# A change to a kernel

A Trainium2 kernel in raw Bass. Each change is traced through the code before it is run; then its result is given, and at the end why.

## The inputs

From the reference program:

~~~python
kernel_name = 'mk_xattn_ffn_d2_seqx_r4_0efcf5'
~~~

The reference program's inputs, by name, type and shape:

~~~text
x: float32 [4, 1024, 256]
ctx_512: float32 [4, 77, 128]
L0_xattn_Wq: float32 [256, 256]
L0_xattn_bq: float32 [256]
L0_xattn_Wk: float32 [128, 256]
L0_xattn_bk: float32 [256]
L0_xattn_Wv: float32 [128, 256]
L0_xattn_bv: float32 [256]
L0_xattn_Wo: float32 [256, 256]
L0_xattn_bo: float32 [256]
L0_ffn_wg: float32 [256, 8]
L0_ffn_w1: float32 [8, 256, 512]
L0_ffn_w3: float32 [8, 256, 512]
L0_ffn_w2: float32 [8, 512, 256]
L1_xattn_Wq: float32 [256, 256]
L1_xattn_Wkv: float32 [512, 128]
L1_xattn_Wo: float32 [256, 256]
L1_ffn_router_W: float32 [256, 15]
L1_ffn_router_b: float32 [15]
L1_ffn_sW1: float32 [256, 256]
L1_ffn_sb1: float32 [256]
L1_ffn_sW2: float32 [256, 256]
L1_ffn_sb2: float32 [256]
L1_ffn_eW1: float32 [15, 256, 256]
L1_ffn_eb1: float32 [15, 256]
L1_ffn_eW2: float32 [15, 256, 256]
L1_ffn_eb2: float32 [15, 256]
~~~

## The kernel

This version passes the check below. Parts that the changes do not touch are left out, as marked.

~~~python
from contextlib import ExitStack
from dataclasses import dataclass
from typing import Callable
import concourse.bass as bass
from concourse import mybir
ALU = mybir.AluOpType
ACT = mybir.ActivationFunctionType
F32 = mybir.dt.float32
F32R = mybir.dt.float32r
I32 = mybir.dt.int32
AX_X = mybir.AxisListType.X
P = 128
# ... lines 13 to 17 left out
NG = TOK // GN
GB = SEQ // GN
DC = D // P
# ... lines 21 to 25 left out
E1, TOP, HID1 = 15, 3, 256
BLK = P
NBLK = (TOP * TOK + E1 * (BLK - 1)) // BLK
REC, REG = D + 3 * TOP, TOK + BLK
# ... lines 30 to 33 left out
class Signal:
    def __init__(self, sem, events, by=1, after=None):
        self.sem, self.by, self.n = sem, by, 0
        self.events = list(events)
        start = after.last if after else 0
# ... lines 39 to 42 left out
    def inc(self, *event):
        assert self.events[self.n] == event, (self.events[self.n], event)
        self.n += 1
        return self.sem, self.by
# ... lines 47 to 55 left out
def grid(*counts):
    out = [()]
    for n in counts:
        out = [e + (i,) for e in out for i in (range(n) if isinstance(n, int) else n)]
    return out
def build(nc, A, out):
    ctx = ExitStack()
    def signal(name, events, by=1, after=None):
        sem = after.sem if after else ctx.enter_context(nc.semaphore("s_" + name))
        return Signal(sem, events, by, after)
    def landing(name, events, after=None):
        return signal(name, events, 16, after)
# ... lines 68 to 75 left out
    with ctx:
# ... lines 77 to 82 left out
        plane_d = nc.dram_tensor("plane_scratch", (TOP * TOK, D), F32, kind="Internal").ap()
# ... lines 84 to 90 left out
        x_io = [landing(f"x_io{g}", [("load",), ("acc",), ("reload",)] + grid(("plane",), TOP) + [("out",)]) for g in range(NG)]
        LAST = (NG - 2, NG - 1)
        PHASES = ("attn0", "gate", "swiglu", "attn1", "router")
        phase_end = ctx.enter_context(nc.semaphore("s_phase_end"))
# ... lines 95 to 98 left out
        for q in range(4):
            ln_out.append(signal(f"ln_out{q}", grid(range(1 - q % 2, NG), GT), after=ln_out[q - 2] if q > 1 else None))
# ... lines 101 to 127 left out
        def end_of(eng, name):
            eng.drain().then_inc(phase_end, 1)
            after(eng, name)
        def after(eng, name):
# ... lines 132 to 180 left out
        def attention(L, phase, wq_d, wk_d, wv_d, wo_d, biased, behind):
# ... lines 182 to 208 left out
                on = sb(st, n + "on", [P, GT, D])
# ... lines 210 to 223 left out
            def add(e, g, half):
                xt = x_sb[:, g * GT + 2 * half:g * GT + 2 * half + 2, :]
                e.wait_ge(*a_y(L, g, half))
                if biased:
                    if g == 0 and half == 0:
                        e.wait_ge(*a_bias["bo"]())
                    e.tensor_tensor(y_sb[half][:], y_sb[half][:],
                                    bob[:].rearrange("p (o d) -> p o d", o=1).broadcast_to([P, 2, D]),
                                    ALU.add).then_inc(*(a_yb.inc(g, half) if g + 1 < NG else a_yb_end.inc(half)))
                    e.wait_ge(*(a_yb(g, half) if g + 1 < NG else a_yb_end(half)))
                e.tensor_tensor(xt, y_sb[half][:], xt, ALU.add).then_inc(
                    *(a_x.inc(L, g, half) if g + 1 < NG else a_x_end.inc(L, half)))
            def pe(e):
                def turn(g, c):
                    if g > 0:
                        e.wait_ge(*a_q_lo(L, g - 1, 1 - c))
                        e.wait_ge(*ln_out[q_ln](g, GT - 1))
                    if g >= 4 and c == 1:
                        e.wait_ge(*a_y(L, g - 4, 1))
                    for j in range(GT):
                        if g == 0 and c == 0:
                            e.wait_ge(*ln_first(q_ln, j))
                        m = e.transpose(bank[c][:, j * P:(j + 1) * P], xn[:, j, c * P:(c + 1) * P], ident[:, :])
                    m.then_inc(*a_xT_p.inc(L, g, c))
# ... lines 248 to 377 left out
                for c in range(DC):
                    turn(0, c)
# ... lines 380 to 387 left out
                for g in range(-1, NG + 1):
                    for i in range(4 * GT):
# ... lines 390 to 411 left out
                        if g + 2 < NG and i in (8, 9):
                            turn(g + 2, i - 8)
# ... lines 414 to 438 left out
            def act(e):
                def apply(g, js):
                    e.wait_ge(*a_shift(L, g))
                    e.wait_ge(*a_xT_p(L, g - 1, DC - 1))
                    for j in js:
                        e.activation(xn[:, j, :], x_sb[:, g * GT + j, :], ACT.Identity, bias=shift[:, g % 2, j:j + 1],
                                     scale=ln[2][:, g % 2, 1, j:j + 1]).then_inc(*ln_out[q_ln].inc(g, j))
                def turned(g, c):
                    e.wait_ge(*a_xT_p(L, g, c))
                    if g > 0:
                        e.wait_ge(*a_q_p(L, g - 1, DC - 1))
                    e.activation(xT_hi[:, c, :], bank[c][:, :], ACT.Copy).then_inc(*a_xT_hi.inc(L, g, c))
# ... lines 451 to 492 left out
                for c in range(DC):
                    turned(0, c)
# ... lines 495 to 517 left out
                apply(1, range(GT))
# ... lines 519 to 523 left out
                for g in range(-1, NG + 1):
                    for s in range(NCK):
                        if s == 0:
                            if 2 <= g + 2 < NG:
                                apply(g + 2, (0, 1))
# ... lines 529 to 534 left out
                        if s == 0:
                            if 2 <= g + 2 < NG:
                                apply(g + 2, (2, 3))
# ... lines 538 to 543 left out
                        if s in (2, 3) and g + 2 < NG:
                            turned(g + 2, s - 2)
# ... lines 546 to 562 left out
                if L == 1:
                    tail.apply(e, 0)
# ... lines 565 to 568 left out
            def dve(e):
                def turned(g, c):
                    e.wait_ge(*a_xT_hi(L, g, c))
                    e.tensor_tensor(xT_lo[:, c, :], bank[c][:, :], f(xT_hi[:, c, :]), ALU.subtract).then_inc(
                        *a_xT_lo.inc(L, g, c))
# ... lines 574 to 623 left out
                def norm(g, part):
                    if part == 0:
                        e.wait_ge(*x_io[g]("load" if L == 0 else "reload"))
# ... lines 627 to 645 left out
                for part in range(2):
                    turned(0, part)
# ... lines 648 to 666 left out
                for g in range(-1, NG + 1):
                    for i in range(4 * GT):
# ... lines 669 to 691 left out
                        if g + 2 < NG and i in (10, 11):
                            turned(g + 2, i - 10)
# ... lines 694 to 716 left out
            def pool(e):
# ... lines 718 to 746 left out
                if L == 0:
                    e.memset(ident[:, :], 0.0).then_inc(*const.inc("zero"))
                    e.wait_ge(*const("zero"))
                    e.affine_select(out=ident[:, :], in_=ident[:, :], compare_op=ALU.not_equal, fill=1.0, base=0,
# ... lines 751 to 754 left out
                if L == 0:
# ... lines 756 to 758 left out
                    e.affine_select(out=head[:], in_=head[:], compare_op=ALU.is_ge, fill=0.0, base=0,
                                    pattern=[[-DH, HC]], channel_multiplier=1).then_inc(*a_mask.inc("head_from"))
                    e.wait_ge(*a_mask("head_from"))
                    e.affine_select(out=head[:], in_=head[:], compare_op=ALU.is_ge, fill=0.0, base=DH - 1,
# ... lines 763 to 765 left out
                    e.affine_select(out=mask[:, 0:1], in_=mask[:, 0:1], compare_op=ALU.is_ge, fill=0.0, base=KV - 1,
                                    pattern=[[0, 1]], channel_multiplier=-1).then_inc(*a_mask.inc("mask_a"))
                    e.affine_select(out=mask[:, 1:2], in_=mask[:, 1:2], compare_op=ALU.is_ge, fill=0.0, base=-KV,
# ... lines 769 to 771 left out
                    e.affine_select(out=rest[:], in_=rest[:], compare_op=ALU.is_ge, fill=0.0, base=0,
                                    pattern=[[-32, 4]], channel_multiplier=1).then_inc(*a_mask.inc("rest_from"))
                    e.wait_ge(*a_mask("rest_from"))
                    e.affine_select(out=rest[:], in_=rest[:], compare_op=ALU.is_ge, fill=0.0, base=REST - 1,
# ... lines 776 to 800 left out
                for i in range(2):
                    for k, (at, end) in enumerate(((0, 1), (4, 7))):
                        for b in range(BATCH):
                            m = e.tensor_copy(vp[:, b, :, at:end, i, DH], mask[:, i:i + 1].rearrange(
                                "p (c r) -> p c r", c=1).broadcast_to([P, DC, end - at]))
# ... lines 806 to 833 left out
                for g in range(NG + 1):
                    if routed(g - 4):
                        send(g - 4, g, range(3))
                    for half in range(2):
                        if g > 1:
                            add(e, g - 2, half)
                        if routed(g - 4):
                            send(g - 4, g, range(3, 6) if half == 0 else range(6, GT * TOP))
# ... lines 842 to 847 left out
                if L == 1:
                    for i in range(GT * TOP):
# ... lines 850 to 854 left out
                else:
                    after(e, phase)
            def sp(e):
                def load_x(g):
                    ts = slice(g * GT, (g + 1) * GT)
                    if L == 0:
                        e.dma_start(x_sb[:, ts, :], x_in[:, ts, :]).then_inc(*x_io[g].inc("load"))
                    else:
                        e.dma_start(x_sb[:, ts, :], rows(acc_d)[:, ts, :]).then_inc(*x_io[g].inc("reload"))
# ... lines 864 to 1009 left out
        class Choice(Behind):
# ... lines 1011 to 1034 left out
            def sp_store(self, e, g):
                ts = slice(g * GT, (g + 1) * GT)
                e.wait_ge(*added(0, g, 1))
                e.dma_start(rows(acc_d)[:, ts, :], x_sb[:, ts, :]).then_inc(*x_io[g].inc("acc"))
# ... lines 1039 to 1044 left out
        g_sel = signal("g_sel", [("spread",), ("prT",), ("first",), ("none",)]
# ... lines 1046 to 1049 left out
        g_sel_p = signal("g_sel_p", [("turn",)] + grid(("count",), BITS)
                         + [("tot",), ("tot2",), ("score",), ("slot",)])
        def expert_choice(phase, score, slot, stage, wts):
# ... lines 1053 to 1071 left out
            def pe(e):
# ... lines 1073 to 1080 left out
                m.then_inc(*g_sel_p.inc("turn"))
# ... lines 1082 to 1110 left out
            def dve(e):
# ... lines 1112 to 1128 left out
                e.wait_ge(*g_sel_p("turn"))
# ... lines 1130 to 1133 left out
                e.memset(found[:], 0).then_inc(*g_sel.inc("none"))
                e.wait_ge(*g_sel("none"))
# ... lines 1136 to 1185 left out
            def pool(e):
# ... lines 1187 to 1190 left out
                e.affine_select(out=same[:], in_=same[:], compare_op=ALU.is_ge, fill=0.0, base=0,
                                pattern=[[-NCH, E0], [0, NCH]], channel_multiplier=1).then_inc(*g_const.inc("from"))
                e.wait_ge(*g_const("from"))
                e.affine_select(out=same[:], in_=same[:], compare_op=ALU.is_ge, fill=0.0, base=NCH - 1,
                                pattern=[[NCH, E0], [0, NCH]], channel_multiplier=-1).then_inc(*g_const.inc("to"))
                e.wait_ge(*g_const("to"))
                e.affine_select(out=before[:], in_=same[:], compare_op=ALU.is_gt, fill=0.0, base=0,
# ... lines 1198 to 1239 left out
        def experts_swiglu(phase, st, score, slot, stage, wts):
# ... lines 1241 to 1272 left out
            def pe(e):
# ... lines 1274 to 1286 left out
                def turn(i, c):
                    if i > 0:
                        e.wait_ge(*s_xT_lo(i - 1, c))
                    e.wait_ge(*s_xs(i, GT - 1))
                    for j in range(GT):
                        m = e.transpose(bank[c][:, j * P:(j + 1) * P], xs[:, j, c * P:(c + 1) * P], ident[:, :])
                    m.then_inc(*s_xT_p.inc(i, c))
                def hidden(i, m_):
                    x, (x_hi, x_lo) = i // NBE, xT[i % 2]
                    ws = slice(m_ * P, (m_ + 1) * P)
                    e.wait_ge(*s_xT_lo(i, DC - 1))
                    for k in range(2):
                        at = (i * HCH + m_) * 2 + k
                        if at >= 3:
                            li, lm, lk = (at - 3) // (2 * HCH), (at - 3) // 2 % HCH, (at - 3) % 2
                            e.wait_ge(*(s_h32 if lk else s_silu)(li, lm))
                        e.wait_ge(*s_w_lo(x, k))
                        for c in range(DC):
                            m = matmul3(e, bank[2 + at % 3][:, :], wview(x, k, 0)[:, c, ws], wview(x, k, 1)[:, c, ws],
                                        x_hi[:, c, :], x_lo[:, c, :], c == 0, c == DC - 1)
                        m.then_inc(*s_h_p.inc(i, m_, k))
                def output(i, j):
                    x, (h_hi, h_lo) = i // NBE, hT[i % 2]
                    ts = slice(j * P, (j + 1) * P)
                    w = bank[5 + j % 2]
                    if j >= 2:
                        e.wait_ge(*s_y(i, j - 2))
                    elif i > 0:
                        e.wait_ge(*s_y(i - 1, GT - 2 + j))
                    e.wait_ge(*s_h_lo(i, HCH - 1))
                    e.wait_ge(*s_w_lo(x, 2))
                    for c in range(HCH):
                        m = matmul3(e, w[:, 0:D], h_hi[:, c, ts], h_lo[:, c, ts], wview(x, 2, 0)[:, c, :],
                                    wview(x, 2, 1)[:, c, :], c == 0, c == HCH - 1)
                    m.then_inc(*s_y_p.inc(i, j))
# ... lines 1322 to 1324 left out
                for c in range(DC):
                    turn(0, c)
                for i in range(NB0 + 1):
                    for s in range(HCH):
                        if s in (1, 2) and i + 1 < NB0:
                            turn(i + 1, s - 1)
                        if i < NB0:
                            hidden(i, s)
                        if i > 0:
                            output(i - 1, s)
# ... lines 1335 to 1340 left out
            def act(e):
# ... lines 1342 to 1356 left out
                def turned(i, c):
                    e.wait_ge(*s_xT_p(i, c))
                    if i >= 2:
                        e.wait_ge(*s_h_p(i - 2, HCH - 1, 1))
                    e.activation(xT[i % 2][0][:, c, :], bank[c][:, :], ACT.Copy).then_inc(*s_xT_hi.inc(i, c))
                def hidden(i, m_):
                    at = i * HCH + m_
                    e.wait_ge(*s_h_p(i, m_, 0))
                    if at >= 2:
                        e.wait_ge(*s_h32((at - 2) // HCH, (at - 2) % HCH))
                    e.activation(silu[m_ % 2][:], bank[2 + 2 * at % 3][:, :], ACT.Silu).then_inc(*s_silu.inc(i, m_))
                    if m_ == 0 and i + 1 < NB0:
                        scaled(i + 1)
                    e.wait_ge(*s_h32(i, m_))
                    if i >= 2:
                        e.wait_ge(*s_y_p(i - 2, GT - 1))
                    e.activation(hT[i % 2][0][:, m_, :], h32[m_ % 2][:], ACT.Copy).then_inc(*s_h_hi.inc(i, m_))
                def output(i, j):
                    e.wait_ge(*s_y_p(i, j))
                    if i >= 2:
                        e.wait_ge(*y0_added[i % 2](i - 2, GT - 1))
                    e.activation(y_sb[i % 2][:, j, :], bank[5 + j % 2][:, 0:D], ACT.Copy).then_inc(*s_y.inc(i, j))
# ... lines 1379 to 1384 left out
                for c in range(DC):
                    turned(0, c)
                for i in range(NB0 + 1):
                    for s in range(HCH):
                        if s in (1, 2) and i + 1 < NB0:
                            turned(i + 1, s - 1)
                        if i < NB0:
                            hidden(i, s)
                        if i > 0:
                            output(i - 1, s)
# ... lines 1395 to 1399 left out
            def dve(e):
# ... lines 1401 to 1447 left out
                def turned(i, c):
                    e.wait_ge(*s_xT_hi(i, c))
                    e.tensor_tensor(xT[i % 2][1][:, c, :], bank[c][:, :], f(xT[i % 2][0][:, c, :]),
                                    ALU.subtract).then_inc(*s_xT_lo.inc(i, c))
# ... lines 1452 to 1455 left out
                def hidden(i, m_):
                    at = i * HCH + m_
                    e.wait_ge(*s_h_p(i, m_, 1))
                    e.wait_ge(*s_silu(i, m_))
                    if at >= 2:
                        e.wait_ge(*s_h_hi((at - 2) // HCH, (at - 2) % HCH))
                    e.tensor_tensor(h32[m_ % 2][:], silu[m_ % 2][:], bank[2 + (2 * at + 1) % 3][:, :],
                                    ALU.mult).then_inc(*s_h32.inc(i, m_))
                    e.wait_ge(*s_h_hi(i, m_))
                    e.tensor_tensor(hT[i % 2][1][:, m_, :], h32[m_ % 2][:], f(hT[i % 2][0][:, m_, :]),
                                    ALU.subtract).then_inc(*s_h_lo.inc(i, m_))
# ... lines 1467 to 1476 left out
                for c in range(DC):
                    turned(0, c)
                for i in range(NB0 + 1):
                    for s in range(HCH):
                        if s in (1, 2) and i + 1 < NB0:
                            turned(i + 1, s - 1)
                        if i < NB0:
                            hidden(i, s)
# ... lines 1485 to 1491 left out
            def pool(e):
# ... lines 1493 to 1503 left out
                def scatter(i):
                    x, half = divmod(i, NBE)
                    if i == 0:
                        for g in range(NG):
                            e.wait_ge(*x_io[g]("acc"))
# ... lines 1509 to 1530 left out
                after(e, phase)
# ... lines 1532 to 1559 left out
        N1, N2 = DC, HID1 // P
# ... lines 1561 to 1565 left out
        r_bias = signal("r_bias", [(k,) for k in ("blank", "hi", "lo", "and", "none", "row", "pick")])
        r_const = signal("r_const", [(k,) for k in ("all1", "experts", "base", "lower1", "lower", "start", "row", "zeros",
                                                    "none", "blocks")])
# ... lines 1569 to 1583 left out
        r_sent = [landing(f"r_sent{i}", grid([g for g in range(NG) if ROW_AT[g] == i], GT * TOP)) for i in range(3)]
        r_blank = [landing("r_blank0", [("nowhere",)] + grid(range(0, E1, 2))), landing("r_blank1", grid(range(1, E1, 2)))]
        r_total_p = signal("r_total_p", [()])
        r_block = signal("r_block", [(k,) for k in (
            "end", "pad", "pad_blocks", "blocks", "blocks_to", "left", "past", "expert", "past_left", "row", "row_block", "row_int",
            "expert_min", "expert_int", "pick")])
        class Route(Behind):
            xT_p, x32_done, logit_p = (signal("r_" + k, grid(NG, 2), after=a) for k, a in (
                ("xT_p", Choice.xT_p), ("x32", Choice.x32_done), ("logit_p", Choice.logit_p)))
            stats_done, var_done = (signal("r_" + k, grid(NG, m), after=a) for k, m, a in (
                ("stats", 2 * GT, Choice.stats_done), ("var", 2, Choice.var_done)))
            rstd_done, shift_done = (signal("r_" + k, grid(NG), after=a) for k, a in (
                ("rstd", Choice.rstd_done), ("shift", Choice.shift_done)))
            def __init__(self, st, rstd, shift):
# ... lines 1598 to 1606 left out
                self.tail = sb(st, n + "tail", [P, 2, GT, 3, TOP])
                self.index, self.gates8 = sb(st, n + "index", [P, GT, 8], mybir.dt.uint32), sb(st, n + "gates8", [P, GT, 8])
                self.pr, self.sel, self.place = (sb(st, n + k, [P, GT, E1]) for k in ("pr", "sel", "place"))
                self.chosen = sb(st, n + "chosen", [P, GT, TOP, E1])
                self.red, self.count = sb(st, n + "red", [P, 3, GT]), sb(st, n + "count", [P, 2, GT + 1, E1])
                self.slot_f, self.slot_i = sb(st, n + "slot_f", [P, GT, TOP]), sb(st, n + "slot_i", [P, 3, GT, TOP], I32)
                self.row_expert, self.row_n = sb(st, n + "row_expert", [P, 1]), sb(st, n + "row_n", [P, 1], I32)
            def sent(self, g):
                return r_sent[ROW_AT[g]](g, GT * TOP - 1)
# ... lines 1616 to 1624 left out
            def pe_ranks(self, e, g):
                e.wait_ge(*r_top(g, "count", GT - 2))
                if g == 0:
                    e.wait_ge(*r_const("lower"))
# ... lines 1629 to 1638 left out
            def act_behind(self, e, g):
                e.wait_ge(*r_top(g, "weight"))
                e.wait_ge(*r_place(g))
                e.activation(self.rec[ROW_AT[g]][:, :, D:REC], self.tail[:, g % 2, :, :, :].rearrange("p t a k -> p t (a k)"),
# ... lines 1643 to 1668 left out
            def dve_number(self, e, g):
                tail = self.tail[:, g % 2, :, :, :]
# ... lines 1671 to 1673 left out
                e.tensor_copy(tail[:, :, 0, :], self.index[:, :, 0:TOP]).then_inc(*r_top.inc(g, "number"))
                e.tensor_tensor(tail[:, :, 2, :], self.gates8[:, :, 0:TOP],
                                self.red[:, 2, :].rearrange("p (t o) -> p t o", o=1).broadcast_to([P, GT, TOP]),
                                ALU.mult).then_inc(*r_top.inc(g, "weight"))
                e.wait_ge(*r_top(g, "number"))
                if g == 0:
                    e.wait_ge(*r_const("start"))
                e.tensor_tensor(
                    self.chosen[:], tail[:, :, 0, :].rearrange("p t (k o) -> p t k o", o=1).broadcast_to([P, GT, TOP, E1]),
                    self.experts[:].rearrange("p (a b e) -> p a b e", a=1, b=1).broadcast_to([P, GT, TOP, E1]),
# ... lines 1684 to 1700 left out
            def dve_place(self, e, g):
# ... lines 1702 to 1705 left out
                e.tensor_tensor(self.chosen[:], self.chosen[:],
                                self.place[:].rearrange("p t (o e) -> p t o e", o=1).broadcast_to([P, GT, TOP, E1]),
# ... lines 1708 to 1725 left out
            def dve_bias(self, e):
# ... lines 1727 to 1735 left out
                e.wait_ge(*r_const("row"))
                e.tensor_scalar(row_n[:], row_n[:], NE - 1, None, ALU.bitwise_and).then_inc(*r_bias.inc("and"))
                e.memset(row_expert[:], -1.0).then_inc(*r_bias.inc("none"))
                e.wait_ge(*r_bias("none"))
# ... lines 1740 to 1743 left out
            def pool_consts(self, e):
                def iota(what, dst, pattern):
                    e.iota(dst, pattern, base=0, channel_multiplier=0, allow_small_or_imprecise_dtypes=True).then_inc(
                        *r_const.inc(what))
                e.memset(self.all1[:], 1.0).then_inc(*r_const.inc("all1"))
                iota("experts", self.experts[:], [[1, E1]])
                iota("base", self.base[:], [[0, GT], [REG, E1]])
                e.memset(self.lower[:], 1.0).then_inc(*r_const.inc("lower1"))
                e.wait_ge(*r_const("lower1"))
                e.affine_select(out=self.lower[:], in_=self.lower[:], compare_op=ALU.is_gt, fill=0.0, base=0,
                                pattern=[[1, P]], channel_multiplier=-1).then_inc(*r_const.inc("lower"))
                e.memset(self.count[:, 0, 0, :], 0.0).then_inc(*r_const.inc("start"))
                e.iota(self.row_n[:], [[0, 1]], base=0, channel_multiplier=1).then_inc(*r_const.inc("row"))
            def pool_root(self, e, g):
                if g >= 2:
                    e.wait_ge(*r_tail(g - 2))
                e.iota(self.tail[:, g % 2, :, 1, :], [[1, GT], [TOK, TOP]], base=g * GT - TOP * TOK, channel_multiplier=NT,
                       allow_small_or_imprecise_dtypes=True).then_inc(*r_place.inc(g))
                super().pool_root(e, g)
            def pool_send(self, e, g, i):
                j, k = divmod(i, TOP)
# ... lines 1765 to 1775 left out
        def router(phase, keep, room, blank, per, per_i, end_i):
            bias, pick, sw_hi, sw_lo, rstd, shift, expert_f, expert_i, row_i, w_hi, w_lo = keep
            past = room[:].rearrange("p c n -> p (c n)")[:, 0:NBLK * E1].rearrange("p (b e) -> p b e", e=E1)
            blocks, blkf = room[:, 3, 120:120 + NBLK], room[:, 3, 240:240 + 2 * NBLK].rearrange("p (k b) -> p k b", k=2)
            def pe(e):
                a, b = LAST
                e.wait_ge(*r_bias("pick"))
                e.wait_ge(*r_bias2())
                e.wait_ge(*r_sw(1))
                route.pe_turn(e, a, 0)
                tail.turn(e, 0)
                route.pe_logits(e, a, 0)
                route.pe_turn(e, a, 1)
                route.pe_logits(e, a, 1)
                for m_ in range(N2):
                    tail.hidden(e, 0, m_)
                route.pe_turn(e, b, 0)
                route.pe_logits(e, b, 0)
# ... lines 1794 to 1814 stand in the diff
                e.dma_start(slots_d[bass.ds(at, BLK), :], blank[:]).then_inc(*r_blank[x % 2].inc(x))
            def act(e):
                a, b = LAST
                route.act_turned(e, a, 0)
                for c in range(DC):
                    tail.turned(e, 0, c)
                route.act_turned(e, a, 1)
                route.act_apply(e, b)
                route.act_exponent(e, a)
                for m_ in range(N2):
                    tail.act_hidden(e, 0, m_)
# ... lines 1826 to 1844 stand in the diff
                def chosen(g):
                    route.dve_logit(e, g)
                    route.dve_sum(e, g)
                    route.dve_top(e, g, range(GT))
                    route.dve_number(e, g)
                    route.dve_count(e, g)
                for part in range(3):
                    route.dve_sums(e, NG - 1, part)
                for c in range(DC):
                    tail.low(e, 0, c)
                chosen(a)
                for m_ in range(N2):
# ... lines 1857 to 1863 stand in the diff
                    e.wait_ge(*r_block(k))
# ... lines 1865 to 1873 stand in the diff
                done("pad_blocks")
                e.tensor_copy(per[:, 0, :], per_i[:]).then_inc(*r_block.inc("blocks"))
                done("blocks")
                e.tensor_tensor_scan(per[:, 1, :], route.all1[:], per[:, 0, :], 0.0, ALU.mult, ALU.add).then_inc(
                    *r_block.inc("blocks_to"))
                e.tensor_scalar(per[:, 2, :], per[:, 0, :], float(-BLK), float(REG), ALU.mult, ALU.add).then_inc(
                    *r_block.inc("left"))
                done("left")
                e.wait_ge(*r_const("blocks"))
                e.tensor_tensor(past, blocks.rearrange("p (b o) -> p b o", o=1).broadcast_to([P, NBLK, E1]),
# ... lines 1884 to 1902 stand in the diff
                e.tensor_scalar(row_i[:], blkf[0:1, 0, :], float(E1 * REG), None, ALU.min).then_inc(
                    *r_block.inc("row_int"))
                e.tensor_scalar(blkf[:, 1, :], expert_f[:], float(E1 - 1), None, ALU.min).then_inc(
                    *r_block.inc("expert_min"))
                done("expert_min")
# ... lines 1908 to 1917 stand in the diff
                e.wait_ge(*r_const("zeros"))
                e.memset(blank[:, D:D + TOP], -1.0).then_inc(*r_const.inc("none"))
                e.iota(blocks, [[1, NBLK]], base=0, channel_multiplier=0, allow_small_or_imprecise_dtypes=True).then_inc(
                    *r_const.inc("blocks"))
                for g in LAST:
                    for i in range(GT * TOP):
                        route.pool_send(e, g, i)
                after(e, phase)
            def sp(e):
                e.wait_ge(*r_const("none"))
# ... lines 1928 to 1934 stand in the diff
                    load_weights(e, i)
                end_of(e, phase)
            return Phase(pe, act, dve, pool, sp)
        b_load = [landing(f"b_load{i}", grid(range(i, NU, XG), CB), a) for i, a in enumerate(a_qmax + [g_xn[0]])]
        b_xT_p, b_xT_hi, b_xT_lo = (signal("b_xT_" + k, grid(NU), after=a) for k, a in (
            ("p", s_xT_p), ("hi", s_xT_hi), ("lo", s_xT_lo)))
        b_h_p, b_h32 = signal("b_h_p", grid(NU), after=s_h_p), signal("b_h32", grid(NU), after=s_h32)
        b_hT_p, b_hT_hi, b_hT_lo = (signal("b_hT_" + k, grid(NU), after=a) for k, a in (
            ("p", s_silu), ("hi", s_h_hi), ("lo", s_h_lo)))
# ... lines 1944 to 1950 stand in the diff
                ("h_lo", (N2,)), ("y_p", (2,)), ("sum", (2,)))}
# ... lines 1952 to 1958 stand in the diff
                self.first, self.done, self.free = first, done, free
                self.x_bank, self.h_bank, self.y_bank = banks
                self.xn, self.x, self.h = xn, x, h
            def x_of(self, g):
                return self.x[(g - self.first) % len(self.x)]
            def h_of(self, g):
                return self.h[(g - self.first) % len(self.h)]
            def wait_free(self, e, what, *at):
                s = self.free[what](*at)
                if s:
                    e.wait_ge(*s)
            def turn(self, e, g):
                e.wait_ge(*self.done["xn"](g))
                for c in range(DC):
                    self.wait_free(e, "x", g, c)
                    for j in range(GT):
                        m = e.transpose(self.x_bank[c][:, j * P:(j + 1) * P], self.xn[:, j, c * P:(c + 1) * P], ident[:, :])
                    m.then_inc(*self.done["xT_p"].inc(g, c))
            def hidden(self, e, g, m_):
                x_hi, x_lo = self.x_of(g)
                ws, w = slice(m_ * P, (m_ + 1) * P), self.h_bank[m_][:, :]
                self.wait_free(e, "h", g, m_)
                e.wait_ge(*self.done["x_lo"](g, DC - 1))
                e.matmul(w, self.bias[:, 0, ws], self.pick[:, NBLK:].broadcast_to([P, GN]), start=True, stop=False)
                for c in range(N1):
                    m = matmul3(e, w, self.sw_hi[:, c, ws], self.sw_lo[:, c, ws], x_hi[c], x_lo[c],
                                False, c == N1 - 1)
                m.then_inc(*self.done["h_p"].inc(g, m_))
            def output(self, e, g, half):
                h_hi, h_lo = self.h_of(g)
                w = self.y_bank[half]
                self.wait_free(e, "y", g, half)
                e.wait_ge(*self.done["h_lo"](g, N2 - 1))
                for o in range(2):
                    ts = slice((2 * half + o) * P, (2 * half + o + 1) * P)
                    to = w[:, o * D:(o + 1) * D]
                    e.matmul(to, self.pick[:, NBLK:].broadcast_to([P, P]), self.bias[:, 1, :], start=True, stop=False)
                    for c in range(N2):
                        m = matmul3(e, to, h_hi[c][:, ts], h_lo[c][:, ts], self.sw_hi[:, N1 + c, :],
                                    self.sw_lo[:, N1 + c, :], False, c == N2 - 1)
                m.then_inc(*self.done["y_p"].inc(g, half))
            def apply(self, e, g):
                self.wait_free(e, "xn", g)
                for j in range(GT):
                    at = g * GT + j
                    m = e.activation(self.xn[:, j, :], x_sb[:, at, :], ACT.Identity, bias=self.shift[:, at:at + 1],
                                     scale=self.rstd[:, at:at + 1])
                m.then_inc(*self.done["xn"].inc(g))
            def turned(self, e, g, c):
                e.wait_ge(*self.done["xT_p"](g, c))
                e.activation(self.x_of(g)[0][c], self.x_bank[c][:, :], ACT.Copy).then_inc(*self.done["x_hi"].inc(g, c))
            def act_hidden(self, e, g, m_):
                e.wait_ge(*self.done["h_p"](g, m_))
                e.activation(self.h_of(g)[0][m_], self.h_bank[m_][:, :], ACT.Relu).then_inc(*self.done["h_hi"].inc(g, m_))
            def low(self, e, g, c):
                x_hi, x_lo = self.x_of(g)
                e.wait_ge(*self.done["x_hi"](g, c))
                e.tensor_tensor(x_lo[c], self.x_bank[c][:, :], f(x_hi[c]), ALU.subtract).then_inc(
                    *self.done["x_lo"].inc(g, c))
            def hidden_low(self, e, g, m_):
                h_hi, h_lo = self.h_of(g)
                e.wait_ge(*self.done["h_hi"](g, m_))
                e.scalar_tensor_tensor(out=h_lo[m_], in0=self.h_bank[m_][:, :], scalar=0.0, in1=f(h_hi[m_]),
                                       op0=ALU.max, op1=ALU.subtract).then_inc(*self.done["h_lo"].inc(g, m_))
            def add(self, e, g, half):
                at = g * GT + 2 * half
                xt = x_sb[:, at:at + 2, :]
                e.wait_ge(*self.done["y_p"](g, half))
                e.tensor_tensor(xt, self.y_bank[half][:, :].rearrange("p (o d) -> p o d", d=D), xt, ALU.add).then_inc(
                    *self.done["sum"].inc(g, half))
# ... lines 2029 to 2036 left out
        def last_steps(keep, xn, x, h):
            free = {"xn": lambda g: u["xT_p"](g - 1, DC - 1) if g > NS else None,
                    "x": lambda g, c: u["x_lo"](g - 1, c) if g > NS else b_xT_lo(NU - 1),
                    "h": lambda g, m_: u["h_lo"](g - 1, m_) if g > NS else b_h32(NU - 1),
                    "y": lambda g, half: u["sum"](g - 1, half) if g > NS else b_hT_lo(NU - 1)}
            return Shared(keep, NS, u, free, (bank[0:2], bank[2:4], bank[4:6]), xn, x, h)
        def block_tiles():
            n = "e1_"
            return ([sb(ctx, n + f"xg{i}", [P, CB, REC]) for i in range(XG)],
                    [[sb(ctx, n + f"xT{i}_{k}", [P, N1, CB, P], F32R) for k in range(2)] for i in range(2)],
                    [sb(ctx, n + f"h32_{i}", [P, CB, HID1]) for i in range(2)],
                    [[sb(ctx, n + f"hT{i}_{k}", [P, N2, CB, P], F32R) for k in range(2)] for i in range(2)],
                    [sb(ctx, n + f"y{i}", [P, CB, D]) for i in range(YB)],
                    sb(ctx, n + "own", [P, CB, 2, TOP]),
                    [sb(ctx, n + f"place{i}", [P, CB, 2]) for i in range(2 * YB)],
                    [sb(ctx, n + f"ids{i}", [P, CB], I32) for i in range(2 * YB)], sb(ctx, n + "xn", [P, GT, D]))
        def experts_relu(keep, xg, xT, h32, hT, y_sb, own, place, ids, xn):
# ... lines 2054 to 2056 left out
            h0 = [[hT[c][k][:].rearrange(flat4) for c in range(N2)] for k in range(2)]
            first = last_steps(keep, xn, [x0], [h0])
            def pe(e):
                expert = {}
                def turn(w, src):
                    for c in range(2):
                        for j in range(CB):
                            m = e.transpose(w[:, (c * CB + j) * P:(c * CB + j + 1) * P], src[:, j, c * P:(c + 1) * P],
                                            ident[:, :])
                    return m
# ... lines 2067 to 2080 left out
                def turn_x(i):
# ... lines 2082 to 2084 left out
                    turn(bank[i % 2], xg[i % XG]).then_inc(*b_xT_p.inc(i))
                def hidden(i):
                    if i >= 2:
                        e.wait_ge(*b_h32(i - 2))
                    e.wait_ge(*b_xT_lo(i))
                    product(bank[2 + i % 2], i, xT[i % 2], 0, 0).then_inc(*b_h_p.inc(i))
                def turn_h(i):
# ... lines 2092 to 2094 left out
                    turn(bank[4 + i % 2], h32[i % 2]).then_inc(*b_hT_p.inc(i))
                def output(i):
                    if i >= 2:
                        e.wait_ge(*b_y(i - 2))
                    e.wait_ge(*b_hT_lo(i))
                    product(bank[6 + i % 2], i, hT[i % 2], N1, 1).then_inc(*b_y_p.inc(i))
# ... lines 2101 to 2103 left out
                for s in range(-3, NU):
                    if s + 3 < NU:
                        turn_x(s + 3)
                    if 0 <= s + 2 < NU:
                        hidden(s + 2)
                    if 0 <= s + 1 < NU:
                        turn_h(s + 1)
                    if s == NU - 2:
                        first.turn(e, NS)
                    if s >= 0:
                        output(s)
                for m_ in range(N2):
                    first.hidden(e, NS, m_)
            def act(e):
                for s in range(-3, NU):
# ... lines 2119 to 2139 left out
                    if s == NU - 2:
                        for c in range(DC):
                            first.turned(e, NS, c)
# ... lines 2143 to 2151 left out
                    if s == 0:
                        first.apply(e, NS)
                    elif s == NU - 2:
                        first.apply(e, NS + 1)
                for m_ in range(N2):
                    first.act_hidden(e, NS, m_)
            def dve(e):
                def low(t, i, w):
                    return e.tensor_tensor(t[i % 2][1][:].rearrange(flat4), w[:, :],
                                           f(t[i % 2][0][:].rearrange(flat4)), ALU.subtract)
                def destination(i):
# ... lines 2163 to 2167 left out
                    for j in range(CB):
                        b = i * CB + j
                        e.scalar_tensor_tensor(
                            out=own[:, j, :, :],
                            in0=x[:, j, D:D + TOP].rearrange("p (o k) -> p o k", o=1).broadcast_to([P, 2, TOP]),
                            scalar=expert_f[:, b:b + 1], in1=x[:, j, D + TOP:REC].rearrange("p (a k) -> p a k", k=TOP),
# ... lines 2174 to 2177 left out
                    e.tensor_scalar(ids[i % (2 * YB)][:], to[:, :, 0], float(TOP * TOK), None, ALU.add).then_inc(
                        *b_id.inc(i, CB + 1))
                for s in range(-3, NU):
                    i = s + 3
                    if i < NU:
                        e.wait_ge(*b_xT_hi(i))
                        low(xT, i, bank[i % 2]).then_inc(*b_xT_lo.inc(i))
                        destination(i)
                    i = s + 1
                    if 0 <= i < NU:
                        e.wait_ge(*b_hT_hi(i))
                        low(hT, i, bank[4 + i % 2]).then_inc(*b_hT_lo.inc(i))
                for c in range(DC):
                    first.low(e, NS, c)
                for m_ in range(N2):
                    first.hidden_low(e, NS, m_)
            def pool(e):
                for i in range(NU):
                    e.wait_ge(*b_id(i, CB + 1))
                    e.wait_ge(*b_y(i))
                    for j in range(CB):
                        e.indirect_dma_start(
                            out=plane_d, out_offset=bass.IndirectOffsetOnAxis(ap=ids[i % (2 * YB)][:, j:j + 1], axis=0),
                            in_=y_sb[i % YB][:, j, :], in_offset=None, bounds_check=TOP * TOK - 1,
# ... lines 2202 to 2217 left out
        def shared(keep, xn, x0, h0, results):
# ... lines 2219 to 2224 left out
            def pe(e):
                steps.turn(e, NS + 1)
                for g in range(NS, NG):
                    if g + 1 < NG:
                        for m_ in range(N2):
                            steps.hidden(e, g + 1, m_)
                    if g + 2 < NG:
                        steps.turn(e, g + 2)
                    for half in range(2):
                        steps.output(e, g, half)
            def act(e):
                for c in range(DC):
                    steps.turned(e, NS + 1, c)
                steps.apply(e, NS + 2)
                for g in range(NS + 1, NG):
                    for m_ in range(N2):
                        steps.act_hidden(e, g, m_)
                    if g + 1 < NG:
                        for c in range(DC):
                            steps.turned(e, g + 1, c)
                    if g + 2 < NG:
                        steps.apply(e, g + 2)
            def dve(e):
                def planes(g):
                    xt = x_sb[:, g * GT:(g + 1) * GT, :]
# ... lines 2250 to 2259 stand in the diff
                    if g + 1 < NG:
                        for m_ in range(N2):
                            steps.hidden_low(e, g + 1, m_)
                    if g + 2 < NG:
                        for c in range(DC):
                            steps.low(e, g + 2, c)
                    for half in range(2):
                        steps.add(e, g, half)
                    k = g - NS
# ... lines 2269 to 2278 stand in the diff
                    e.wait_ge(*b_stored[(NU - 1 - k) % YB](NU - 1 - k, CB - 1))
                for g in range(NG):
                    for k in range(TOP):
                        e.dma_start(results[:, g, k, :, :],
                                    plane_d[k * TOK:(k + 1) * TOK, :].rearrange("(p t) d -> p t d", t=NT)[
# ... lines 2284 to 2290 stand in the diff
            return Phase(pe, act, dve, pool, sp)
        choice = Choice()
        attn0 = attention(0, "attn0", A["L0_xattn_Wq"], A["L0_xattn_Wk"], A["L0_xattn_Wv"], A["L0_xattn_Wo"], True, choice)
        with ExitStack() as st:
            score, slot = sb(st, "e0_score", [P, NT, E0]), sb(st, "e0_slot", [P, NT, E0])
            stage = sb(st, "e0_stage", [P, sum(COLS)])
            wts = [(sb(st, f"e0_w_hi{i}", [P, sum(COLS)], F32R), sb(st, f"e0_w_lo{i}", [P, sum(COLS)], F32R))
                   for i in range(2)]
            gate = expert_choice("gate", score, slot, stage, wts)
            swiglu = experts_swiglu("swiglu", st, score, slot, stage, wts)
        rstd, shift = sb(ctx, "e1_rstd", [P, NT]), sb(ctx, "e1_shift", [P, NT])
        with ExitStack() as st:
            route = Route(st, rstd, shift)
            attn1 = attention(1, "attn1", A["L1_WqT"], A["L1_WkT"], A["L1_WvT"], A["L1_WoT"], False, route)
            room0 = router_tiles(st)
        room1 = block_tiles()
        keep = (sb(ctx, "e1_bias", [P, 2, D], F32R), sb(ctx, "e1_pick", [P, NBLK + 1], F32R),
                sb(ctx, "e1_sw_hi", [P, N1 + N2, D], F32R), sb(ctx, "e1_sw_lo", [P, N1 + N2, D], F32R),
                rstd, shift, sb(ctx, "e1_expert_f", [P, NBLK]),
                sb(ctx, "e1_expert_i", [1, NBLK], I32), sb(ctx, "e1_row_i", [1, NBLK], I32))
        with ExitStack() as st:
            w_hi = sb(st, "e1_w_hi", [P, E1, N1 + N2, D], F32R)
            with ExitStack() as low:
                sb(low, "e1_w_lo_first", [P, 7, N1 + N2, D])
                bias_tiles = sb(low, "e1_braw", [2 * NE, 2, D]), sb(low, "e1_blo", [2 * NE, 2, D], F32R)
            keep += (w_hi, sb(st, "e1_w_lo", [P, E1, N1 + N2, D], F32R))
            routing = router("router", keep, *room0)
            blocks, *first = experts_relu(keep, *room1)
            tail = tail_steps(keep, first[0])
        results = sb(ctx, "e1_results", [P, NG, TOP, GT, D])
        summed = shared(keep, *first, results)
# ... lines 2322 to 2371 left out
def kernel(**inputs):
# ... lines 2373 to 2390 left out
    return r.results[0]["out_x"]
~~~

## The check

Each version is built for the chip and then run in the instruction-level simulator with its race detector on. The run must end, and the outputs must be finite and agree with the reference within bounds. A version can fail by a data race, a semaphore race, a deadlock, NaN or inf, wrong values, a read of memory that it has not written, or a refusal by the build. The simulator fills memory that was never written with NaN and refuses most reads of bytes that still belong to an earlier tile.

## Change 1, to the kernel above

~~~diff
--- before.py
+++ after.py
@@ -1794,21 +1794,13 @@
                 route.pe_turn(e, b, 1)
                 route.pe_ranks(e, a)
                 route.pe_logits(e, b, 1)
-                tail.turn(e, 1)
-                for half in range(2):
-                    tail.output(e, 0, half)
                 route.pe_ranks(e, b)
                 e.wait_ge(*r_top(NG - 1, "count", GT - 1))
                 e.wait_ge(*r_top(NG - 1, "place"))
                 e.matmul(bank[7][:, 64:64 + E1], route.all1[:, 0:1].broadcast_to([P, P]),
                          route.count[:, (NG - 1) % 2, GT, :], start=True, stop=True).then_inc(*r_total_p.inc())
-                for g in range(1, NS):
-                    for m_ in range(N2):
-                        tail.hidden(e, g, m_)
-                    if g + 1 < NS:
-                        tail.turn(e, g + 1)
-                    for half in range(2):
-                        tail.output(e, g, half)
+                for half in range(2):
+                    tail.output(e, 0, half)
                 end_of(e, phase)
             def fill(e, x):
                 at = e.value_load(end_i[0:1, x:x + 1], min_val=0, max_val=E1 * REG - BLK)
@@ -1826,19 +1818,11 @@
                 route.act_turned(e, b, 0)
                 route.act_behind(e, a)
                 route.act_turned(e, b, 1)
-                tail.apply(e, 1)
                 route.act_exponent(e, b)
-                for c in range(DC):
-                    tail.turned(e, 1, c)
                 route.act_behind(e, b)
-                for g in range(1, NS):
-                    if g + 1 < NS:
-                        tail.apply(e, g + 1)
-                    for m_ in range(N2):
-                        tail.act_hidden(e, g, m_)
-                    if g + 1 < NS:
-                        for c in range(DC):
-                            tail.turned(e, g + 1, c)
+                e.wait_ge(*r_block("end"))
+                for x in range(1, E1, 2):
+                    fill(e, x)
                 end_of(e, phase)
             def dve(e):
                 a, b = LAST
@@ -1857,7 +1841,6 @@
                     tail.hidden_low(e, 0, m_)
                 route.dve_place(e, a)
                 chosen(b)
-                tail.low(e, 1, 0)
                 route.dve_place(e, b)
                 total = bank[7][:, 64:64 + E1]
                 def done(k):
@@ -1865,9 +1848,6 @@
                 e.wait_ge(*r_total_p())
                 e.tensor_tensor(end_i[:], total[0:1, :], route.base[0:1, 0, :], ALU.add).then_inc(*r_block.inc("end"))
                 e.tensor_scalar(per_i[:], total, float(BLK - 1), None, ALU.add).then_inc(*r_block.inc("pad"))
-                tail.add(e, 0, 0)
-                tail.low(e, 1, 1)
-                tail.add(e, 0, 1)
                 done("pad")
                 e.tensor_scalar(per_i[:], per_i[:], BLK.bit_length() - 1, None, ALU.arith_shift_right).then_inc(
                     *r_block.inc("pad_blocks"))
@@ -1884,19 +1864,13 @@
                                 per[:, 1, :].rearrange("p (o e) -> p o e", o=1).broadcast_to([P, NBLK, E1]),
                                 ALU.is_ge).then_inc(*r_block.inc("past"))
                 done("past")
-                for m_ in range(N2):
-                    tail.hidden_low(e, 1, m_)
                 e.tensor_reduce(expert_f[:], past, AX_X, ALU.add).then_inc(*r_block.inc("expert"))
                 done("expert")
-                tail.low(e, 2, 0)
                 e.tensor_tensor(past, past, per[:, 2, :].rearrange("p (o e) -> p o e", o=1).broadcast_to(
                     [P, NBLK, E1]), ALU.mult).then_inc(*r_block.inc("past_left"))
                 done("past_left")
-                tail.low(e, 2, 1)
-                tail.add(e, 1, 0)
                 e.tensor_reduce(blkf[:, 0, :], past, AX_X, ALU.add).then_inc(*r_block.inc("row"))
                 done("row")
-                tail.add(e, 1, 1)
                 e.scalar_tensor_tensor(out=blkf[:, 0, :], in0=blocks, scalar=float(BLK), in1=blkf[:, 0, :],
                                        op0=ALU.mult, op1=ALU.add).then_inc(*r_block.inc("row_block"))
                 done("row_block")
@@ -1908,10 +1882,8 @@
                 e.tensor_copy(expert_i[:], blkf[0:1, 1, :]).then_inc(*r_block.inc("expert_int"))
                 e.tensor_scalar(pick[:, 0:NBLK], blkf[:, 1, :], route.row_expert[:], None, ALU.is_equal).then_inc(
                     *r_block.inc("pick"))
-                for m_ in range(N2):
-                    tail.hidden_low(e, 2, m_)
                 for half in range(2):
-                    tail.add(e, 2, half)
+                    tail.add(e, 0, half)
                 end_of(e, phase)
             def pool(e):
                 e.memset(blank[:], 0.0).then_inc(*r_const.inc("zeros"))
@@ -1928,7 +1900,7 @@
                 e.dma_start(slots_d[E1 * REG:E1 * REG + BLK, :], blank[:]).then_inc(
                     *r_blank[0].inc("nowhere"))
                 e.wait_ge(*r_block("end"))
-                for x in range(E1):
+                for x in range(0, E1, 2):
                     fill(e, x)
                 e.wait_ge(*t["y_p"](NS - 1, 1))
                 for i in range(W_LAST, len(W_PARTS)):
@@ -1944,7 +1916,7 @@
         b_id = signal("b_id", grid(NU, CB + 2), after=s_xs)
         b_y_p, b_y = signal("b_y_p", grid(NU), after=s_y_p), signal("b_y", grid(NU), after=s_y)
         b_stored = [landing(f"b_stored{i}", grid(range(i, NU, YB), CB), s_gather[i]) for i in range(YB)]
-        NS = 3
+        NS = 1
         def shared_signals(n, groups, after):
             return {k: signal(n + k, grid(groups, *m), after=after.get(k)) for k, m in (
                 ("xn", ()), ("xT_p", (DC,)), ("x_hi", (DC,)), ("x_lo", (DC,)), ("h_p", (N2,)), ("h_hi", (N2,)),
@@ -1952,7 +1924,7 @@
         t = shared_signals("t_", NS, {"xn": ln_out[2], "xT_p": a_xT_p, "x_hi": a_xT_hi, "x_lo": a_xT_lo, "h_p": a_q_p,
                                       "h_hi": a_q_hi, "h_lo": a_q_lo, "y_p": a_y_p, "sum": a_x_end})
         u = shared_signals("f_", range(NS, NG), {"xn": ln_out[3], "xT_p": Route.xT_p, "x_hi": Route.x32_done})
-        f_plane, f_pair = signal("f_plane", grid(NG, 2), after=r_block), signal("f_pair", grid(NG), after=r_const)
+        f_plane = signal("f_plane", grid(NG, TOP), after=r_block)
         class Shared:
             def __init__(self, keep, first, done, free, banks, xn, x, h):
                 self.bias, self.pick, self.sw_hi, self.sw_lo, self.rstd, self.shift = keep[:6]
@@ -2250,10 +2222,10 @@
                     e.wait_ge(*x_io[g]("plane", TOP - 1))
                     if g >= NS:
                         e.wait_ge(*u["sum"](g, 1))
-                    e.tensor_tensor(xt, results[:, g, 0, :, :], xt, ALU.add).then_inc(*f_plane.inc(g, 0))
-                    e.wait_ge(*f_plane(g, 0))
-                    e.wait_ge(*f_pair(g))
-                    e.tensor_tensor(xt, results[:, g, 1, :, :], xt, ALU.add).then_inc(*f_plane.inc(g, 1))
+                    for k in range(TOP):
+                        if k:
+                            e.wait_ge(*f_plane(g, k - 1))
+                        e.tensor_tensor(xt, results[:, g, k, :, :], xt, ALU.add).then_inc(*f_plane.inc(g, k))
                 for c in range(DC):
                     steps.low(e, NS + 1, c)
                 for g in range(NS, NG):
@@ -2269,10 +2241,7 @@
                     for i in range(k * NG // (NG - NS), (k + 1) * NG // (NG - NS)):
                         planes(i)
             def pool(e):
-                for g in range(NG):
-                    e.wait_ge(*x_io[g]("plane", TOP - 1))
-                    e.tensor_tensor(results[:, g, 1, :, :], results[:, g, 2, :, :], results[:, g, 1, :, :], ALU.add).then_inc(
-                        *f_pair.inc(g))
+                pass
             def sp(e):
                 e.wait_ge(*b_y(NU - 1))
                 for k in range(YB):
@@ -2284,7 +2253,7 @@
                                         :, g * GT:(g + 1) * GT, :]).then_inc(*x_io[g].inc("plane", k))
                 for g in range(NG):
                     ts = slice(g * GT, (g + 1) * GT)
-                    e.wait_ge(*f_plane(g, 1))
+                    e.wait_ge(*f_plane(g, TOP - 1))
                     e.dma_start(out_v[:, ts, :], x_sb[:, ts, :]).then_inc(*x_io[g].inc("out"))
                 for g in range(NG):
                     e.wait_ge(*x_io[g]("out"))
~~~

### Trace

1. Hunks in order.
 - PE router: drops `tail.turn(e, 1)` and the tail loop over groups 1 and 2, and moves `tail.output(e, 0, half)` behind the matmul into `bank[7][:, 64:64 + E1]`.
 - ACT router: drops tail work for groups 1 and 2; adds `e.wait_ge(*r_block("end"))` and `fill(e, x)` for odd x (reads `end_i`, `blank`; writes `slots_d`; increments `r_blank[1]`).
 - DVE router: drops `tail.low`, `hidden_low` and `add` for later groups; moves `tail.add(e, 0, half)` to the end.
 - SP router: fills only even x.
 - `NS` goes from 3 to 1, resizing signals `t` and `u`.
 - `f_plane` becomes grid(NG, TOP); `f_pair` goes.
 - `planes` adds three planes in turn on DVE; Pool's pair sums go.
 - SP's output waits `f_plane(g, TOP - 1)`.

2. PE and bank 7. Could group 0's output clobber the total, which DVE reads for "end" and "pad"? The old order wrote output(0), then the total, then did `tail.add(e, 0, 0)`. If the tail's y banks held columns 64 on of bank 7, the old total would have spoiled the output, so that overlap is excluded by the old data flow. The same holds for `pe_ranks(e, b)`, which formerly stood between output(0) and its add. `output` waits `h_lo(0, N2 - 1)`, incremented by DVE's `tail.hidden_low(e, 0, m_)` before `dve_place(e, a)`. It also calls `wait_free(e, "y", ...)`, whose tail definition is left out. No later PE group needs a release from DVE.

3. DVE and possible deadlock. `e.wait_ge(*r_total_p())` needs the total matmul, which PE issues after waiting "count" and "place" of NG - 1. DVE issues both in `chosen(b)` and `dve_place(e, b)`, before the wait. `tail.add(e, 0, half)` needs `y_p(0, half)`, which PE issues without needing "pick" of `r_block`. The removed `low` and `hidden_low` calls go with the removed PE and ACT calls. No cycle appears here.

4. Signals with `NS = 1`. `t` has group 0 only: `xn`, `xT_p`, `x_hi`, `x_lo`, `h_p`, `h_hi`, `h_lo`, `y_p` and `sum`, all still produced for group 0 in printed or kept lines. `u` runs from 1 to NG - 1. `first.apply(e, NS)` is group 1, `first.turn(e, NS)` is group 1 at s = NU - 2, and `first.apply(e, NS + 1)` waits `u["xT_p"](1, DC - 1)`, issued by that turn. In `shared`, PE starts with turn(2), then hidden(2), turn(3), output(1). A middle trip, g = 3, is hidden(4), turn(5), output(3). The last, g = NG - 1, is output only. ACT and DVE follow the same groups. `Signal.inc` asserts event order, and the groups ascend.

5. Planes. With `NS = 1` and, as an example, NG = 8, the ranges are k = 0: {0}; k = 1: {1}; k = 5: {5}; k = 6: {6, 7}, at g = 7. Every i is at most g, so `u["sum"](i, 1)` has already been issued on DVE. For g = 0, `tail.add` was followed by DVE's `end_of`, which drains.
 The three adds are chained by `e.wait_ge(*f_plane(g, k - 1))`, and the third plane is landed under `x_io[g]("plane", TOP - 1)`. All three operands are in SBUF. SP's store waits event (g, 2), the last writer. `f_pair` has no remaining reader, and Pool no longer writes `results`. The step closes on the f_plane waits.

6. The SP wait `t["y_p"](NS - 1, 1)`. In the old code it meant y_p(2, 1), whose `output` needed `h_lo(2, N2 - 1)`, issued on DVE after "pick". It now means y_p(0, 1), which can land just behind the total matmul while DVE still computes `past` and `per`. The loads that follow, `load_weights(e, i)` for i from `W_LAST`, start earlier relative to DVE's chain. Whether those bytes overlay the routing tiles depends on left-out lines (`W_PARTS`, `load_weights`, `router_tiles`). It stays an open risk and not a finding.

7. Odd fills on ACT: the address. `fill` is printed whole: `value_load(end_i[0:1, x:x + 1], ...)`, then `e.dma_start(slots_d[bass.ds(at, BLK), :], blank[:])`. ACT's wait for "end" covers the DVE write of `end_i`. Offsets are x * REG + count with REG = TOK + BLK, so 128 rows fit in each region and even and odd fills are disjoint. The Trainium skill's DMA page lets ACT issue plain HWDGE copies. `r_blank[1]` has events 1, 3, ..., 13, seven in order, now only from ACT; `r_blank[0]` keeps "nowhere" and 0, 2, ..., 14 from SP. No semaphore is shared by the two queues.

8. Odd fills on ACT: the source. Who orders `blank`? Pool writes it twice in the router: `e.memset(blank[:], 0.0)` with event "zeros", then `e.memset(blank[:, D:D + TOP], -1.0).then_inc(*r_const.inc("none"))`. SP begins with `e.wait_ge(*r_const("none"))`, which used to cover all fifteen fills. ACT's new lines hold only `e.wait_ge(*r_block("end"))`. Does "end" imply "none"?
 - "end" is a DVE increment after `r_total_p`, which PE increments after `r_top` waits. `r_top` events shown are DVE work.
 - The printed `r_const` waits ahead of it are "lower" on PE and "start" and "row" on DVE. In the event list these are positions 5, 6 and 7; "none" is 9.
 - DVE waits `r_const("blocks")`, position 10, only after "left", which follows "end". That wait would cover "none", but comes too late for ACT.
 - Pool's router code has the two memsets, the iota and then the sends for `LAST`. A transitive path would have to start at "none" or "blocks". ACT's `act_behind(e, b)` waits "weight" and `r_place(b)`; `r_place` is incremented in `pool_root`, which is not called in Pool's router code, so it precedes the memsets.
 Left-out lines of `act_behind` may wait on "none" or "blocks".

9. Direction of the hazard. The architecture page of the Trainium skill says engines run in parallel and are ordered only by semaphores. Pool starts the memsets early and DVE's chain is long, so stale data in a real schedule is unlikely. A detector that asks for an ordering sees ACT's DMA read of `blank` and Pool's write of `blank` with no printed edge. SP's own wait cannot help ACT, since SP signals ACT nothing in these lines.

10. Weighing. Arithmetic, deadlock, the plane sums and the semaphore counts close. Ranked first is the unordered pair on `blank` between Pool's memset with event "none" and ACT's odd fills, present on every schedule unless a left-out line orders it. Second is the earlier weight load of step 6, also a data race if the bytes overlap. Against the first stands only the possibility of an unseen chain. The forecast is a data race, with moderate confidence.

Verdict before the run: it fails with a data race (chance of passing: 38 in 100).

### Result

The version failed with a data race.

~~~text
RaceCondition: Single-core race (core 0)
READ(e1_blank) without proper synchronization with prior op WRITE(e1_blank) which is Pool instruction #512, but this READ is only synchronized with Pool instructions through #508. The current op is SDMA packets on HWDGE queue of Activation (qActDynamicHW) engines 0,1,2,3,4,5,6,7,8,9,10,11,12,13,14,15 (#2 on engine 0).
Prior Instruction I-3922 :  PL Memset wait:S[s_phase_end]>=18 out=[dt.float32@e1_blank_set:[[265, 128], [1, 265]]] mode=Const constant=0  update:S[s_r_const]++1
Current Instruction I-6650 : ACT DMACopy out=[dt.float32@slots_scratch_set:R[Activation_tmp_6648][[265, 128], [1, 265]], R64[Activation_bcreg1_lo:Activation_bcreg1_hi]] in=[dt.float32@e1_blank_set:[[265, 128], [1, 265]], R64[Activation_bcreg1_lo:Activation_bcreg1_hi]] queue=qActDynamicHW mode=Copy oob_is_err=True cce_op=AluOpType.bypass single_packet=False ant_dge_precooked=True  update:S[s_r_blank1]+=16
~~~

## Trying a fix

Step 8 found it. The READ of e1_blank is ACT's odd fill, I-6650; the unsynchronized WRITE is Pool's "zeros" memset, I-3922, Pool instruction #512. ACT is synchronized only through #508. A wait on "none" covers both memsets; SP already has it.

~~~diff
--- before.py
+++ after.py
@@ -1822,4 +1822,5 @@
                 route.act_behind(e, b)
                 e.wait_ge(*r_block("end"))
+                e.wait_ge(*r_const("none"))
                 for x in range(1, E1, 2):
                     fill(e, x)
~~~

Pool waits for "zeros" before the memset that signals "none", so the new wait orders both writes before every odd fill. Pool's memsets need nothing from these fills, so no cycle appears, and no event count changes. What remains is the earlier weight load behind t["y_p"](NS - 1, 1), and left-out waits on r_blank[1], either of which could show a second race. A pass is more likely than not. Chance of passing: 66 in 100.

The patched version passed the check.

The run confirms the "none" wait on ACT and shows that neither doubt of the forecast, the earlier weight load or the left-out waits on `r_blank[1]`, hides a second fault that the check finds; the patched version was not run on a chip. The patch cures the fault. The odd fills stay on ACT, and only a start before "none" is given up. No hunk was tested alone.

## Why change 1 failed

The deciding rule is from the architecture page of the Trainium skill: engines run in parallel and only semaphores order them. Before the change, SP made all fifteen fills behind `e.wait_ge(*r_const("none"))`; the seven that moved left that wait behind.

A chip has no other order here either: odd fills could copy old bytes instead of zeros and the -1.0 markers. Pool probably finishes early, but no printed line guarantees that; not run.

The trace in hindsight. Step 8 decided it and holds: ACT's new lines wait only for "end", while "none" is event 9 of `r_const` and the printed waits ahead of "end" reach 7 at most. Step 10 names the memset with event "none"; that one is unordered too, but the message reports the earlier "zeros" memset. Steps 6 and 8 left doubts on left-out lines. The result closes step 8's: no unseen chain covered the "zeros" memset. Step 6's suspicion, which step 10 ranks second, the earlier weight load behind `t["y_p"](NS - 1, 1)`, is left unchanged in the patched version, which passed, so the check found no race there. The recounts hold: seven odd fills, and planes {6, 7} at g = 7 for the assumed NG = 8.

To carry over. When part of a DMA loop moves to another issuing engine, list the waits its old engine made before the loop, for the source buffer and the destination as well as the address, and check that the new engine makes or inherits each one that the moved part needs.
